# Layer-1 attention: move the second-batch value projections and query/key products in the PE order, with the matching PSUM bank waits and ScalarE evacuation order

A Trainium2 kernel in raw Bass, reviewed for correctness before it was run.

## The reference

~~~python
import numpy as np
import jax
import jax.numpy as jnp
def _softmax(x, axis=-1):
    return jax.nn.softmax(x, axis=axis)
def _gelu(x):
    return jax.nn.gelu(x, approximate=True)
def _silu(x):
    return jax.nn.silu(x)
def _sigmoid(x):
    return jax.nn.sigmoid(x)
def _layernorm(x, axis=-1, eps=1e-05):
    m = jnp.mean(x, axis=axis, keepdims=True)
    v = jnp.var(x, axis=axis, keepdims=True)
    return (x - m) / jnp.sqrt(v + eps)
def _scatter_add(tgt, idx, src, axis=0):
    return tgt.at[idx].add(src)
def _segment_sum(src, seg, n):
    return jax.ops.segment_sum(src, seg, n)
kernel_name = 'mk_adaln_d2_jaxref_r8_f7acf5'
def setup_inputs(seed: int=0):
    np.random.seed(seed)
    _w = jnp.asarray
    def _L0_attn_setup():
        import jax, jax.numpy as jnp
        import numpy as np
        B, T, C = (8, 256, 256)
        HEAD = 256
        key = jax.random.key(seed)
        ks = jax.random.split(key, 4)
        s = 1.0 / np.sqrt(C)
        return {'x': jax.random.normal(ks[0], (B, T, C), dtype=jnp.float32), 'Wq': jax.random.normal(ks[1], (C, HEAD), dtype=jnp.float32) * s, 'bq': jnp.zeros((HEAD,), dtype=jnp.float32), 'Wk': jax.random.normal(ks[2], (C, HEAD), dtype=jnp.float32) * s, 'bk': jnp.zeros((HEAD,), dtype=jnp.float32), 'Wv': jax.random.normal(ks[3], (C, HEAD), dtype=jnp.float32) * s, 'bv': jnp.zeros((HEAD,), dtype=jnp.float32)}
    _L0_attn_in = _L0_attn_setup()
    def _L0_ffn_setup():
        import jax, jax.numpy as jnp
        import numpy as np
        H = 256
        E = 64
        I = 64
        SI = 64
        TOP_K = 8
        B, T = (2, 64)
        key = jax.random.key(seed)
        ks = jax.random.split(key, 8)
        s = 0.02
        return {'h': jax.random.normal(ks[0], (B, T, H), jnp.float32), 'gate_w': jax.random.normal(ks[1], (E, H), jnp.float32) * s, 'gu_w': jax.random.normal(ks[2], (E, 2 * I, H), jnp.float32) * s, 'dp_w': jax.random.normal(ks[3], (E, H, I), jnp.float32) * s, 'sh_gate_w': jax.random.normal(ks[4], (SI, H), jnp.float32) * s, 'sh_up_w': jax.random.normal(ks[5], (SI, H), jnp.float32) * s, 'sh_down_w': jax.random.normal(ks[6], (H, SI), jnp.float32) * s, 'sh_gate1_w': jax.random.normal(ks[7], (1, H), jnp.float32) * s}
    _L0_ffn_in = _L0_ffn_setup()
    _L0_c = _w((lambda *s: np.random.randn(*s).astype(np.float32) * 0.05)(2, 256))
    _L0_wmod = _w((lambda *s: np.random.randn(*s).astype(np.float32) * 0.05)(256, 6 * 256) * 256 ** (-0.5))
    def _L1_attn_setup():
        import jax, jax.numpy as jnp
        import numpy as np
        B, S, D_IN = (4, 256, 256)
        D_OUT, NUM_HEADS = (256, 16)
        HEAD_DIM = D_OUT // NUM_HEADS
        key = jax.random.key(seed)
        ks = jax.random.split(key, 6)
        s = 0.02
        return {'x': jax.random.normal(ks[0], (B, S, D_IN), dtype=jnp.float32), 'W_query': jax.random.normal(ks[1], (D_IN, D_OUT), dtype=jnp.float32) * s, 'W_key': jax.random.normal(ks[2], (D_IN, D_OUT), dtype=jnp.float32) * s, 'W_value': jax.random.normal(ks[3], (D_IN, D_OUT), dtype=jnp.float32) * s, 'W_out': jax.random.normal(ks[4], (D_OUT, D_OUT), dtype=jnp.float32) * s, 'b_out': jax.random.normal(ks[5], (D_OUT,), dtype=jnp.float32) * s}
    _L1_attn_in = _L1_attn_setup()
    def _L1_ffn_setup():
        import jax, jax.numpy as jnp
        import numpy as np
        HIDDEN = 256
        INTER = 1024
        RETRIEVAL = 128
        NUM_EXPERTS = 512
        NUM_KEYS = 64
        TOP_K = 8
        B, S = (4, 256)
        key = jax.random.key(seed)
        ks = jax.random.split(key, 8)
        sc = 0.02
        return {'hidden_states': jax.random.normal(ks[0], (B, S, HIDDEN), jnp.float32), 'W_q': jax.random.normal(ks[1], (HIDDEN, RETRIEVAL), jnp.float32) * sc, 'keys': jax.random.normal(ks[2], (2, RETRIEVAL // 2, NUM_KEYS), jnp.float32) * sc, 'down_embed': jax.random.normal(ks[3], (NUM_EXPERTS, HIDDEN), jnp.float32) * sc, 'up_embed': jax.random.normal(ks[4], (NUM_EXPERTS, HIDDEN), jnp.float32) * sc, 'gate_w': jax.random.normal(ks[5], (HIDDEN, INTER), jnp.float32) * sc, 'up_w': jax.random.normal(ks[6], (HIDDEN, INTER), jnp.float32) * sc, 'down_w': jax.random.normal(ks[7], (INTER, HIDDEN), jnp.float32) * sc}
    _L1_ffn_in = _L1_ffn_setup()
    _L1_c = _w((lambda *s: np.random.randn(*s).astype(np.float32) * 0.05)(2, 256))
    _L1_wmod = _w((lambda *s: np.random.randn(*s).astype(np.float32) * 0.05)(256, 6 * 256) * 256 ** (-0.5))
    _d = {'L0_attn_x': _L0_attn_in['x'], 'L0_attn_Wq': _L0_attn_in['Wq'], 'L0_attn_bq': _L0_attn_in['bq'], 'L0_attn_Wk': _L0_attn_in['Wk'], 'L0_attn_bk': _L0_attn_in['bk'], 'L0_attn_Wv': _L0_attn_in['Wv'], 'L0_attn_bv': _L0_attn_in['bv'], 'L0_ffn_gate_w': _L0_ffn_in['gate_w'], 'L0_ffn_gu_w': _L0_ffn_in['gu_w'], 'L0_ffn_dp_w': _L0_ffn_in['dp_w'], 'L0_ffn_sh_gate_w': _L0_ffn_in['sh_gate_w'], 'L0_ffn_sh_up_w': _L0_ffn_in['sh_up_w'], 'L0_ffn_sh_down_w': _L0_ffn_in['sh_down_w'], 'L0_ffn_sh_gate1_w': _L0_ffn_in['sh_gate1_w'], 'L0_c': _L0_c, 'L0_wmod': _L0_wmod, 'L1_attn_W_query': _L1_attn_in['W_query'], 'L1_attn_W_key': _L1_attn_in['W_key'], 'L1_attn_W_value': _L1_attn_in['W_value'], 'L1_attn_W_out': _L1_attn_in['W_out'], 'L1_attn_b_out': _L1_attn_in['b_out'], 'L1_ffn_W_q': _L1_ffn_in['W_q'], 'L1_ffn_keys': _L1_ffn_in['keys'], 'L1_ffn_down_embed': _L1_ffn_in['down_embed'], 'L1_ffn_up_embed': _L1_ffn_in['up_embed'], 'L1_ffn_gate_w': _L1_ffn_in['gate_w'], 'L1_ffn_up_w': _L1_ffn_in['up_w'], 'L1_ffn_down_w': _L1_ffn_in['down_w'], 'L1_c': _L1_c, 'L1_wmod': _L1_wmod}
    _x0 = _d['L0_attn_x']
    _d['L0_attn_x'] = jax.random.normal(jax.random.fold_in(jax.random.key(seed), 1), (2, 1024, 256), dtype=_x0.dtype)
    del _x0
    return _d
def reference(L0_attn_x, L0_attn_Wq, L0_attn_bq, L0_attn_Wk, L0_attn_bk, L0_attn_Wv, L0_attn_bv, L0_ffn_gate_w, L0_ffn_gu_w, L0_ffn_dp_w, L0_ffn_sh_gate_w, L0_ffn_sh_up_w, L0_ffn_sh_down_w, L0_ffn_sh_gate1_w, L0_c, L0_wmod, L1_attn_W_query, L1_attn_W_key, L1_attn_W_value, L1_attn_W_out, L1_attn_b_out, L1_ffn_W_q, L1_ffn_keys, L1_ffn_down_embed, L1_ffn_up_embed, L1_ffn_gate_w, L1_ffn_up_w, L1_ffn_down_w, L1_c, L1_wmod):
    def _L0_attn_ref(x, Wq, bq, Wk, bk, Wv, bv):
        import jax, jax.numpy as jnp
        import numpy as np
        B, T, C = (8, 256, 256)
        HEAD = 256
        q = jnp.einsum('btc,ch->bth', x, Wq) + bq
        k = jnp.einsum('btc,ch->bth', x, Wk) + bk
        v = jnp.einsum('btc,ch->bth', x, Wv) + bv
        scale = jnp.asarray(HEAD, x.dtype) ** (-0.5)
        w = jnp.einsum('bqh,bkh->bqk', q, k) * scale
        t = x.shape[1]
        causal = jnp.tril(jnp.ones((t, t), dtype=bool))
        w = jnp.where(causal, w, -jnp.inf)
        w = jax.nn.softmax(w, axis=-1)
        out = jnp.einsum('bqk,bkh->bqh', w, v)
        return out
    def _L0_ffn_ref(h, gate_w, gu_w, dp_w, sh_gate_w, sh_up_w, sh_down_w, sh_gate1_w):
        import jax, jax.numpy as jnp
        import numpy as np
        H = 256
        E = 64
        I = 64
        SI = 64
        TOP_K = 8
        B, T = (2, 64)
        Bb, Tt, Hh = h.shape
        x = h.reshape(Bb * Tt, Hh)
        N = x.shape[0]
        logits = x @ gate_w.T
        topv, topi = jax.lax.top_k(logits, TOP_K)
        rw = jax.nn.softmax(topv.astype(jnp.float32), axis=-1).astype(x.dtype)
        W = jnp.zeros((N, E), x.dtype).at[jnp.arange(N)[:, None], topi].set(rw)
        gu = jnp.einsum('nh,eih->nei', x, gu_w)
        gate, up = (gu[..., :I], gu[..., I:])
        inter = jax.nn.silu(gate) * up
        inter_w = inter * W[:, :, None]
        out = jnp.einsum('nei,ehi->nh', inter_w, dp_w)
        sh_inter = jax.nn.silu(x @ sh_gate_w.T) * (x @ sh_up_w.T)
        sh_out = sh_inter @ sh_down_w.T
        sh_g = jax.nn.sigmoid(x @ sh_gate1_w.T)
        out = out + sh_g * sh_out
        return out.reshape(Bb, Tt, Hh)
    def _L1_attn_ref(x, W_query, W_key, W_value, W_out, b_out):
        import jax, jax.numpy as jnp
        import numpy as np
        B, S, D_IN = (4, 256, 256)
        D_OUT, NUM_HEADS = (256, 16)
        HEAD_DIM = D_OUT // NUM_HEADS
        b, n, _ = x.shape
        q = (x @ W_query).reshape(b, n, NUM_HEADS, HEAD_DIM).transpose(0, 2, 1, 3)
        k = (x @ W_key).reshape(b, n, NUM_HEADS, HEAD_DIM).transpose(0, 2, 1, 3)
        v = (x @ W_value).reshape(b, n, NUM_HEADS, HEAD_DIM).transpose(0, 2, 1, 3)
        scores = jnp.einsum('bhqd,bhkd->bhqk', q, k)
        causal = jnp.triu(jnp.ones((n, n), dtype=bool), k=1)
        scores = jnp.where(causal, -jnp.inf, scores)
        attn = jax.nn.softmax(scores / jnp.sqrt(jnp.float32(HEAD_DIM)), axis=-1)
        ctx = jnp.einsum('bhqk,bhkd->bhqd', attn, v)
        ctx = ctx.transpose(0, 2, 1, 3).reshape(b, n, D_OUT)
        return ctx @ W_out + b_out
    def _L1_ffn_ref(hidden_states, W_q, keys, down_embed, up_embed, gate_w, up_w, down_w):
        import jax, jax.numpy as jnp
        import numpy as np
        HIDDEN = 256
        INTER = 1024
        RETRIEVAL = 128
        NUM_EXPERTS = 512
        NUM_KEYS = 64
        TOP_K = 8
        B, S = (4, 256)
        b, s, h = hidden_states.shape
        n = b * s
        queries = (hidden_states @ W_q).reshape(2, n, RETRIEVAL // 2)
        routing = jnp.einsum('tnd,tdk->tnk', queries, keys)
        scores2, idx2 = jax.lax.top_k(routing, TOP_K)
        sx, sy = (scores2[0], scores2[1])
        ix, iy = (idx2[0], idx2[1])
        all_scores = (sx[:, :, None] + sy[:, None, :]).reshape(n, TOP_K * TOP_K)
        all_idx = (ix[:, :, None] * NUM_KEYS + iy[:, None, :]).reshape(n, TOP_K * TOP_K)
        scores, pk = jax.lax.top_k(all_scores, TOP_K)
        indices = jnp.take_along_axis(all_idx, pk, axis=-1)
        de = down_embed[indices]
        ue = up_embed[indices]
        x = hidden_states.reshape(n, h)
        ew = jnp.einsum('nh,nkh->nk', x, de)
        ew = jax.nn.silu(ew) * jax.nn.softmax(scores, axis=-1)
        experts_states = jnp.einsum('nk,nkh->nh', ew, ue).reshape(b, s, h)
        mlp = jax.nn.silu(x @ gate_w) * (x @ up_w) @ down_w
        return mlp.reshape(b, s, h) + experts_states
    x = L0_attn_x
    mod = (_silu(L0_c) @ L0_wmod).reshape(L0_c.shape[0], 6, 1, -1)
    sa, ca, ga, sb, cb, gb = (mod[:, 0], mod[:, 1], mod[:, 2], mod[:, 3], mod[:, 4], mod[:, 5])
    ga = (2 * (ga >= 0) - 1) * jnp.maximum(jnp.abs(ga), 0.25)
    gb = (2 * (gb >= 0) - 1) * jnp.maximum(jnp.abs(gb), 0.25)
    h = _layernorm(x, axis=-1) * (1 + ca) + sa
    x = x + ga * _L0_attn_ref(h, L0_attn_Wq, L0_attn_bq, L0_attn_Wk, L0_attn_bk, L0_attn_Wv, L0_attn_bv)
    h = _layernorm(x, axis=-1) * (1 + cb) + sb
    x = x + gb * _L0_ffn_ref(h, L0_ffn_gate_w, L0_ffn_gu_w, L0_ffn_dp_w, L0_ffn_sh_gate_w, L0_ffn_sh_up_w, L0_ffn_sh_down_w, L0_ffn_sh_gate1_w)
    mod = (_silu(L1_c) @ L1_wmod).reshape(L1_c.shape[0], 6, 1, -1)
    sa, ca, ga, sb, cb, gb = (mod[:, 0], mod[:, 1], mod[:, 2], mod[:, 3], mod[:, 4], mod[:, 5])
    ga = (2 * (ga >= 0) - 1) * jnp.maximum(jnp.abs(ga), 0.25)
    gb = (2 * (gb >= 0) - 1) * jnp.maximum(jnp.abs(gb), 0.25)
    h = _layernorm(x, axis=-1) * (1 + ca) + sa
    x = x + ga * _L1_attn_ref(h, L1_attn_W_query, L1_attn_W_key, L1_attn_W_value, L1_attn_W_out, L1_attn_b_out)
    h = _layernorm(x, axis=-1) * (1 + cb) + sb
    x = x + gb * _L1_ffn_ref(h, L1_ffn_W_q, L1_ffn_keys, L1_ffn_down_embed, L1_ffn_up_embed, L1_ffn_gate_w, L1_ffn_up_w, L1_ffn_down_w)
    return x
_drawn_inputs = setup_inputs
def setup_inputs(seed=0):
    import zlib
    import numpy as np
    out = dict(_drawn_inputs(seed))
    spreads = {'L0_attn_bq': (0.0, 0.8), 'L0_attn_bk': (0.0, 2.0), 'L0_attn_bv': (0.0, 0.337)}
    factors = {'L0_ffn_gate_w': 8.0,
     'L0_ffn_gu_w': 8.0,
     'L0_ffn_dp_w': 8.0,
     'L0_ffn_sh_gate_w': 8.0,
     'L0_ffn_sh_up_w': 8.0,
     'L0_ffn_sh_down_w': 8.0,
     'L0_ffn_sh_gate1_w': 8.0,
     'L1_attn_W_query': 8.0,
     'L1_attn_W_key': 8.0,
     'L1_attn_W_value': 8.0,
     'L1_attn_W_out': 8.0,
     'L1_attn_b_out': 8.0,
     'L1_ffn_W_q': 64.0,
     'L1_ffn_keys': 64.0,
     'L1_ffn_down_embed': 30.288,
     'L1_ffn_up_embed': 27.44,
     'L1_ffn_gate_w': 6.764,
     'L1_ffn_up_w': 6.688,
     'L1_ffn_down_w': 6.679,
     'L1_c': 5.408,
     'L1_wmod': 5.619}
    for name, (base, spread) in spreads.items():
        noise = np.random.default_rng([zlib.crc32(name.encode()), seed]).standard_normal(out[name].shape)
        drawn = base * np.exp(spread * noise) if base else spread * noise
        out[name] = jnp.asarray(drawn.astype(out[name].dtype))
    for name, factor in factors.items():
        out[name] = (out[name] * factor).astype(out[name].dtype)
    return out
~~~

## The kernel before

This version passed the check below.

Parts that the change does not touch are left out, as marked.

~~~python
from contextlib import ExitStack
import concourse.bass as bass
from concourse import mybir
F32 = mybir.dt.float32
F32R = mybir.dt.float32r
BF16 = mybir.dt.bfloat16
U32 = mybir.dt.uint32
ALU = mybir.AluOpType
ACT = mybir.ActivationFunctionType
AX = mybir.AxisListType
P = 128
BATCH, SEQ, D = 2, 1024, 256
T = BATCH * SEQ
NT = T // P
TB = SEQ // P
KC = D // P
GW = 512
NG = T // GW
GB = SEQ // GW
EPS = 1e-5
E0, I0, TOPK = 64, 64, 8
PAIRS0 = E0 // 2 + 1
HEADS, HD = 16, 16
INTER = 1024
PAIRS1 = INTER // P
R1, NKEY, NEXP = 128, 64, 512
NA = NEXP // NKEY
SHIFT_A, SCALE_A, GATE_A, SHIFT_B, SCALE_B, GATE_B = range(6)
HQ = 4
MASKED = -1.0e30
REPLACED = -3.0e38
C_ID, C_MS, C_MT, C_BLK, C_IOTA, C_RANK, C_SEL, C_SELR = 0, 128, 256, 384, 392, 456, 464, 976
C_N = 1104
# ... lines 34 to 44 left out
def build(nc, a):
    ctx = ExitStack()
    held = []
    def sem(name):
        held.append(nc.alloc_semaphore(name=name))
# ... lines 50 to 54 left out
    def sb(stack, name, shape, dt=F32):
        return stack.enter_context(nc.sbuf_tensor(name, shape, dt))
    with ctx:
        wt_dram = nc.dram_tensor("router_weights_t", (2 * PAIRS0, T), F32, kind="Internal").ap()
        qk_dram = nc.dram_tensor("qk_parts", (2, 3, BATCH * D, SEQ), BF16, kind="Internal").ap()
        ps = ctx.enter_context(nc.psum_tensor("ps", [P, 8, GW], F32))
        consts = sb(ctx, "consts", [P, C_N])
        cbf = sb(ctx, "cbf", [P, 384], BF16)
        x_tok = sb(ctx, "x_tok", [P, NT, D])
        h_t = sb(ctx, "h_t", [P, KC, T])
        h_hi = sb(ctx, "h_hi", [P, KC, T], F32R)
        h_lo = sb(ctx, "h_lo", [P, KC, T], F32R)
# ... lines 67 to 109 left out
        def ln_modulate(layer, shift, scale, g, bank):
            for c in range(KC):
                last = nc.scalar.activation(h_t[:, c, g * GW:(g + 1) * GW], ps[:, bank + c, :], ACT.Identity,
                                            bias=mod_col(layer, shift, c, g // GB),
                                            scale=mod_col(layer, scale, c, g // GB))
# ... lines 115 to 121 left out
        def low_h(pool, g, s_split):
            cols = slice(g * GW, (g + 1) * GW)
            pool.wait_ge(s_split, g + 1)
            return nc.gpsimd.tensor_tensor(h_lo[:, :, cols], h_t[:, :, cols], h_hi[:, :, cols].bitcast(F32),
                                           ALU.subtract)
        def chain(name, engine):
# ... lines 128 to 158 left out
        def ffn(tag, layer, pairs, w_ap, weighted, raw_in, homes, side=None, prepare=None, kept_out=None,
                ahead=None, tail=None, front=None, s_wst=None):
            with ExitStack() as st:
                S = lambda n: sem(f"{tag}_{n}")
                units = 2 * pairs
                W = 3 * D
# ... lines 165 to 178 left out
                HEAD, LAG = 6, 3
# ... lines 180 to 491 left out
        raw_in_moe = [sem(f"d_raw{i}") for i in range(3)]
        wqkv1 = sb(ctx, "wqkv1", [P, 3, KC, D])
        with ExitStack() as st:
            E2 = E0 + 2
# ... lines 496 to 511 left out
            probs = wmod[:, :, :].rearrange("p k n -> p (k n)").rearrange("p (a n) -> p a n", a=3)
            probs_t = h_t[:, :, SEQ:]
            mx = sb(st, "mx", [P, NT])
            nmx = sb(st, "nmx", [P, NT])
# ... lines 516 to 702 left out
            T_BANK = (0, 2, 4, 4)
            L_BANK = (6, 7, 6, 7)
            BACK_BANK = (4, 5, 5, 7)
            LAST, HELD = "down 0", "down 1"
            def pt_count(t):
                return t + len([u for u in hi_blocks if u < t]) + 1
            def front_sync(sp, at):
# ... lines 710 to 712 left out
                if at == 0:
# ... lines 714 to 716 left out
                    for n, w in enumerate(("wq1", "wk1", "wv1")):
                        sp.dma_start(wqkv1[:, n], a[w].rearrange("(k p) n -> p k n", p=P)).then_inc(s_w1, 16)
                    sp.wait_ge(s_pt, pt_count(NT - 1) + 1)
                    sp.dma_start(wmod[:, :, :], a["wmod1"].rearrange("(k p) n -> p k n", p=P)).then_inc(s_wmod1, 16)
# ... lines 721 to 726 left out
            def front_tensor(pe, u):
# ... lines 728 to 772 left out
                def logits(g):
# ... lines 774 to 778 left out
                    for i in range(4):
                        t = 4 * g + i
                        for k in range(KC):
                            last = nc.tensor.matmul(ps[:, L_BANK[g], i * E2:(i + 1) * E2],
                                                    h_t[:, k, t * P:(t + 1) * P], gw[:, k, :],
                                                    start=k == 0, stop=k == KC - 1)
                    last.then_inc(s_lg, 1)
# ... lines 786 to 1015 left out
        NU = BATCH * HEADS
        NV = NU // HQ
        KR = 6 * HD
        KM = KR + 3
        STORED = 16 * 2 * HQ
# ... lines 1021 to 1030 left out
        def normed(g, link, halves=range(KC)):
            cols = slice(g * GW, (g + 1) * GW)
            for k in halves:
                last = nc.vector.reciprocal(h_t[:, k, cols], zb[:, k, cols].bitcast(F32))
            link(last)
            for k in halves:
                last = nc.vector.tensor_tensor(h_t[:, k, cols], cxt[:, k, cols].bitcast(F32), h_t[:, k, cols],
                                               ALU.mult)
            return last
        with ExitStack() as vst:
            vs = sb(vst, "v_ones", [P, NU, TB, 2 * HD])
            qk = sb(vst, "qk", [P, 2, 2 * HQ, SEQ], BF16)
            qk_t = h_t[:, :, :].bitcast(BF16).rearrange("p k (s h n) -> p (k s) h n", s=1, h=HQ)
            qs = [qk[:, 0, 0:HQ, :], qk[:, 0, HQ:, :], qk_t[:, 0]]
            ks = [qk[:, 1, 0:HQ, :], qk[:, 1, HQ:, :], qk_t[:, 1]]
            mparts = sb(vst, "mparts", [P, 3 * HQ * TB], BF16)
            mrow = sb(vst, "mrow", [3 * HQ * TB, P], BF16)
            parts = sb(vst, "parts", [P, 4, 3, GW], BF16)
            part1, part2, part3 = [parts[:, :, n, :] for n in range(3)]
            causal = sb(vst, "causal", [P, SEQ])
            qk_in = [sem(f"f_qk{i}") for i in range(3)]
            s_sts = [sem(f"e_st{i}") for i in range(4)]
            def load_qk(sp, v):
                slot = v % 3
                rows = qk_dram.rearrange("w n (u d) t -> w n d u t", d=HD)
                for r, n in ((0, 3), (3, 2), (5, 1)):
                    for i in range(n):
                        at = slice(r + i, KR, 6)
                        sp.dma_start(qs[slot][at, :, :],
                                     rows[0, i, :, v * HQ:(v + 1) * HQ, :]).then_inc(qk_in[slot], 16)
                        sp.dma_start(ks[slot][at, :, :],
                                     rows[1, 3 - n, :, v * HQ:(v + 1) * HQ, :]).then_inc(qk_in[slot], 16)
            rest = rzb0[:, :, :].rearrange("p k (r n) -> p (k r) n", n=GW)
            s_ln, s_lnt, s_h, s_proj, s_vp, s_p1, s_rest, s_p2, s_p3, s_v, s_ones = [sem(f"e_{n}") for n in
                ("ln", "lnt", "h", "proj", "vproj", "p1", "rest", "p2", "p3", "v", "ones")]
            NJ = 4 * NG
            def projected(j):
                b, n = divmod(j, 4 * GB)
                m, n = divmod(n, 2 * GB)
                return b * GB + n // 2, n % 2, m
            v_tile = lambda t: vs[:, (t // TB) * HEADS:(t // TB + 1) * HEADS, t % TB, 0:HD]
            v_bank = lambda t: ps[:, 6 + (t % 4) // 2 if t < NT // BATCH else 2 + (t % TB) // 2,
                                  (t % 2) * D:(t % 2 + 1) * D].rearrange("p (h d) -> p h d", h=HEADS)
            with ExitStack() as st:
                tiles = [(0, j) for j in range(4)] + [(1, j) for j in range(8)]
                NTI = len(tiles)
                STEPS = NTI * HQ
                LAG = 2
                EARLY, LATE_ROWS, LEAD = 2, 3, 9
                entries = []
                for v in range(NV + 1):
                    for n in range(HQ * TB):
                        if v < NV:
                            entries.append((v, n))
                        if v and n == (LATE_ROWS if v > 1 else 0):
                            entries.append((v - 1, HQ * TB))
                place = {e: n for n, e in enumerate(entries)}
                ahead = place[0, HQ * TB] + 1 + EARLY
                due = [min(len(entries), ahead + (at * 3 + min(h, 2) + 1) * (HQ * TB + 1) // (3 * NTI)
                           + min(LEAD, at * LEAD // NTI)) for at in range(NV * NTI) for h in range(HQ)]
                p_pre = xn[:, :, :].rearrange("p (r a) d -> p r (a d)", a=2)
                p_post = rzb0[:, :, :].rearrange("p k (r n) -> p (k r) n", n=GW)
                diagonal = [n for n, (g, j) in enumerate(tiles) if j >= 4 * g]
                def p_tiles(at):
                    n = (at % 3) * HQ
                    return p_pre[:, n:n + HQ, :] if n < 8 else p_post
                def p_tile(at, h):
                    n = (at % 3) * HQ + h
                    return p_pre[:, n, :] if n < 8 else p_post[:, n - 8, :]
                hmax = sb(st, "hmax", [P, 2, HQ * TB])
                hrest = sb(st, "hrest", [P, HQ * TB])
                masked = sb(st, "masked", [P, 2, SEQ])
                s_si, s_mx, s_dch, s_mp, s_rows, s_st, s_exp, s_av, s_cx, s_fill, s_msk = [sem(f"f_{n}") for n in
                    ("s", "mx", "dve", "mp", "rows", "st", "exp", "av", "cx", "fill", "msk")]
                s_cst = [sem("f_cst0"), sem("f_cst1")]
                s_bank = [0, 6]
                ST, AV = 2, 5
                VP = NT // BATCH // 2
                def product_at(at):
                    n = at - 2 - 2 * VP
                    return (8 + n // 2, n % 2) if 0 <= n < 16 else None
                def remainder_at(at):
                    n = at - 6 - 2 * VP
                    return 8 + n // 2 if 0 <= n < 16 and n % 2 == 0 else None
                def width(n):
                    g, j = tiles[n]
                    return (4 * g + 4 - max(4 * g, j)) * P
                with nc.Block() as block:
                    @block.sync
                    def _(sp):
                        def rows(v):
                            slot = v % 3
                            sp.wait_ge(s_mx, place[v, HQ * TB] + 1)
                            sp.dma_start(qs[slot][KR:KM, :, :].rearrange("p h (i q) -> p (h i) q", q=P),
                                         mrow[:, :]).then_inc(s_rows, 16)
                        def store(v):
                            b = v // (NV // BATCH)
                            sp.wait_ge(s_cx, 2 * (v + 1))
                            for h in range(HQ):
                                u = (v * HQ + h) % HEADS
                                at = slice((u % TB) * HD, (u % TB + 1) * HD)
                                k = u // TB
                                for dst, r in ((cxt, 32 * h), (zb, 32 * h + HD)):
                                    sp.dma_start(dst[at, k, b * SEQ:(b + 1) * SEQ].bitcast(F32),
                                                 cx[r:r + HD, v % 2, :]).then_inc(s_cst[v % 2], 16)
                        for j in range(NJ):
                            g, w, m = projected(j)
                            b, col = g // GB, (g % GB) * GW
                            if j == 4:
                                for i in range(4):
                                    sp.wait_ge(s_sts[i], 16)
                                load_qk(sp, 0)
                            if j == 8:
                                load_qk(sp, 1)
                            sp.wait_ge(s_p3, j + 1)
                            sp.dma_start(qk_dram[w, :, b * D + m * P:b * D + (m + 1) * P, col:col + GW]
                                         .rearrange("n p c -> p n c"), parts[:, j % 4]).then_inc(s_sts[j % 4], 16)
                        sp.wait_ge(s_proj, NJ)
                        rows(0)
                        for i in range(4):
                            sp.wait_ge(s_sts[i], 16 * 2)
                        load_qk(sp, 2)
                        sp.dma_start(wo[:, :, :], a["wo1"].rearrange("(k p) n -> p k n", p=P)).then_inc(s_wo, 16)
                        sp.dma_start(bo[:, :], a["bo1"]).then_inc(s_wo, 16)
                        for v in range(NV):
                            if v and v + 2 < NV:
                                if v + 2 == NV // BATCH:
                                    for i in range(4):
                                        sp.wait_ge(s_sts[i], 16 * NG)
                                sp.wait_ge(s_st, v * STEPS)
                                load_qk(sp, v + 2)
                            if v:
                                store(v - 1)
                            if v + 1 < NV:
                                rows(v + 1)
                        sp.wait_ge(s_cx, 2 * NV - 1)
                        store_last(sp, 0)
                    @block.gpsimd
                    def _(pool):
                        ln_pool(pool, 2, range(GB, NG))
                        for j in range(NJ):
                            pool.wait_ge(s_p2, j + 1)
                            if j >= 4:
                                pool.wait_ge(s_sts[j % 4], 16 * (j // 4))
                            nc.gpsimd.tensor_tensor(part3[:, j % 4, :], rest[:, j % 4, :], part2[:, j % 4, :],
                                                    ALU.subtract).then_inc(s_p3, 1)
                            if j == 7:
                                nc.gpsimd.memset(vs[:, :, :, HD:], 1.0).then_inc(s_ones, 1)
                            if j == 11:
                                pool.wait_ge(s_p3, j + 1)
                                nc.gpsimd.memset(ks[0][KR:KM, :, :], 1.0).then_inc(s_ones, 1)
                                pool.wait_ge(s_ones, 2)
                        pool.wait_ge(s_proj, NJ)
                        pool.wait_ge(s_p3, NJ)
                        for v in range(NV):
                            for n in diagonal:
                                at = v * NTI + n
                                pool.wait_ge(s_exp, (at + 1) * HQ)
                                here = p_tiles(at)[:, :, 0:P]
                                nc.gpsimd.affine_select(here, here, pattern=[[0, HQ], [1, P]], base=0,
                                                        channel_multiplier=-1, compare_op=ALU.is_ge,
                                                        fill=0.0).then_inc(s_msk, 1)
                                if v == 0 and n in diagonal[2:4]:
                                    other = 1 + diagonal[2:4].index(n)
                                    pool.wait_ge(s_msk, diagonal.index(n) + 1)
                                    nc.gpsimd.memset(ks[other][KR:KM, :, :], 1.0).then_inc(s_fill, 1)
                                    pool.wait_ge(s_fill, other)
                    @block.tensor
                    def _(pe):
                        def max_item(v, n):
                            at = place[v, n]
                            bank = s_bank[at % 2]
                            if at == 0:
                                pe.wait_ge(s_h, NG - 1)
                                pe.wait_ge(s_v, NT // BATCH)
                            if at >= 2:
                                pe.wait_ge(s_mx, at - 1)
                            if n == HQ * TB:
                                pe.wait_ge(s_mp, v + 1)
                                nc.tensor.transpose(ps[0:3 * HQ * TB, bank, 0:64].bitcast(BF16), mparts[:, :],
                                                    ident_b).then_inc(s_si, 1)
                                return
                            if n == 0:
                                pe.wait_ge(qk_in[v % 3], 12 * 16 * (v // 3 + 1))
                            h, i = divmod(n, TB)
                            k = (i + 1) * P
                            for lo in range(0, k, GW):
                                wd = min(GW, k - lo)
                                out = ps[:, bank + lo // GW, 0:wd]
                                last = nc.tensor.matmul(out, qs[v % 3][0:KR, h, i * P:(i + 1) * P],
                                                        ks[v % 3][0:KR, h, lo:lo + wd], start=True, stop=True)
                            last.then_inc(s_si, 1)
                        def st_tile(v, n, h):
                            g, j = tiles[n]
                            q0 = max(4 * g, j)
                            wd = width(n)
                            s = (v * NTI + n) * HQ + h
                            if n == 0 and h == 0:
                                pe.wait_ge(s_rows, 16 * (v + 1))
                            if s == 0:
                                pe.wait_ge(s_rest, NJ)
                                pe.wait_ge(s_ones, 2)
                            if s in (STEPS, 2 * STEPS):
                                pe.wait_ge(s_fill, s // STEPS)
                            if s >= 3:
                                pe.wait_ge(s_exp, s - 2)
                            out = ps[:, ST + s % 3, 0:wd]
                            last = nc.tensor.matmul(out, ks[v % 3][0:KM, h, j * P:(j + 1) * P],
                                                    qs[v % 3][0:KM, h, q0 * P:q0 * P + wd], start=True, stop=True)
                            last.then_inc(s_st, 1)
                        def av_tiles(at):
                            v, n = divmod(at, NTI)
                            g, j = tiles[n]
                            off = (max(4 * g, j) - 4 * g) * P
                            if j == 0 and at:
                                pe.wait_ge(s_cx, 2 * v + g)
                            if n in diagonal:
                                pe.wait_ge(s_msk, v * len(diagonal) + diagonal.index(n) + 1)
                            else:
                                pe.wait_ge(s_exp, (at + 1) * HQ)
                            for h in range(HQ):
                                last = nc.tensor.matmul(ps[32 * h:32 * h + 32, AV, off:GW], vs[:, v * HQ + h, j, :],
                                                        p_tile(at, h)[:, 0:GW - off],
                                                        start=j == 0, stop=j == 4 * g + 3)
                            last.then_inc(s_av, 1)
                        def transposed(g):
                            if g >= GB:
                                pe.wait_ge(s_ln, g - GB + 1)
                            if g >= 2:
                                pe.wait_ge(s_h, g - 1)
                            ln_transposes(g, 0).then_inc(s_lnt, 1)
                        def product(j, k):
                            g, w, m = projected(j)
                            if k == 0 and g and j % 2 == 0:
                                pe.wait_ge(s_h, g)
                            if k == 0 and 8 <= j < 12:
                                pe.wait_ge(s_v, NT // BATCH + 2 * (j - 8) + 2)
                            elif k == 0 and j >= 4:
                                pe.wait_ge(s_rest, j - 3)
                            ins = nc.tensor.matmul(ps[:, 2 + j % 4, :], wqkv1[:, w, k, m * P:(m + 1) * P],
                                                   h_t[:, k, g * GW:(g + 1) * GW], start=k == 0, stop=k == KC - 1)
                            if k == KC - 1:
                                ins.then_inc(s_proj, 1)
                        def valued_late(p, i):
                            t = NT // BATCH + 2 * p + i
                            if i == 0:
                                pe.wait_ge(s_rest, p + 5)
                            for k in range(KC):
                                last = nc.tensor.matmul(ps[:, 2 + p, i * D:(i + 1) * D], h_t[:, k, t * P:(t + 1) * P],
                                                        wqkv1[:, 2, k, :], start=k == 0, stop=k == KC - 1)
                            if i == 1:
                                last.then_inc(s_vp, 1)
                        def valued(g):
                            if g:
                                pe.wait_ge(s_h, g)
                            for m in range(2):
                                if g:
                                    pe.wait_ge(s_v, 4 * (g - 1) + 2 * m + 2)
                                for i in range(2):
                                    t = 4 * g + 2 * m + i
                                    for k in range(KC):
                                        last = nc.tensor.matmul(ps[:, 6 + m, i * D:(i + 1) * D],
                                                                h_t[:, k, t * P:(t + 1) * P], wqkv1[:, 2, k, :],
                                                                start=k == 0, stop=k == KC - 1)
                                last.then_inc(s_vp, 1)
                        for g in range(GB):
                            transposed(g + 1)
                            for j in range(4 * g, 4 * g + 4):
                                for k in range(KC):
                                    product(j, k)
                        transposed(NG - 1)
                        for g in range(GB):
                            valued(g)
                        done = ahead
                        for n, e in enumerate(entries[0:ahead]):
                            max_item(*e)
                            if 2 <= n < 2 + 2 * VP:
                                valued_late((n - 2) // 2, n % 2)
                            if product_at(n):
                                product(*product_at(n))
                        for at in range(NV * NTI):
                            v, n = divmod(at, NTI)
                            for h in range(HQ):
                                st_tile(v, n, h)
                                for e in entries[done:due[at * HQ + h]]:
                                    max_item(*e)
                                done = max(done, due[at * HQ + h])
                            if at >= LAG:
                                av_tiles(at - LAG)
                        for at in range(NV * NTI - LAG, NV * NTI):
                            av_tiles(at)
                    @block.scalar
                    def _(act):
                        def context(v, g):
                            act.wait_ge(s_av, v * NTI + (4 if g == 0 else NTI))
                            if g == 0 and v >= 2:
                                act.wait_ge(s_cst[v % 2], STORED * (v // 2))
                            nc.scalar.copy(cx[:, v % 2, g * GW:(g + 1) * GW], ps[:, AV, :]).then_inc(s_cx, 1)
                        def modulate(g):
                            act.wait_ge(s_lnt, g)
                            ln_modulate(1, SHIFT_A, SCALE_A, g, 0).then_inc(s_h, 1)
                        def first(j):
                            act.wait_ge(s_proj, j + 1)
                            if j >= 4:
                                act.wait_ge(s_sts[j % 4], 16 * (j // 4))
                            nc.scalar.copy(part1[:, j % 4, :], ps[:, 2 + j % 4, :]).then_inc(s_p1, 1)
                        def second(j):
                            act.wait_ge(s_rest, j + 1)
                            nc.scalar.copy(part2[:, j % 4, :], rest[:, j % 4, :]).then_inc(s_p2, 1)
                        def split(g):
                            for j in range(4 * g, 4 * g + 4):
                                first(j)
                                if j % 4:
                                    second(j - 1)
                            second(4 * g + 3)
                        def values_out(g):
                            for t in range(4 * g, 4 * g + 4):
                                act.wait_ge(s_vp, 2 * g + (t % 4) // 2 + 1)
                                nc.scalar.copy(v_tile(t), v_bank(t)).then_inc(s_v, 1)
                        modulate(1)
                        split(0)
                        modulate(2)
                        split(1)
                        modulate(3)
                        for g in range(NG):
                            values_out(g)
                        split(2)
                        split(3)
                        act.wait_ge(s_p3, NJ)
                        for at in range(NV * NTI):
                            v, n = divmod(at, NTI)
                            w = width(n)
                            if n == LAG and v:
                                context(v - 1, 1)
                            if n == LAG + 4:
                                context(v, 0)
                            if at >= 3:
                                act.wait_ge(s_av, at - 2)
                            for h in range(HQ):
                                s = at * HQ + h
                                act.wait_ge(s_st, s + 1)
                                nc.scalar.activation(p_tile(at, h)[:, 0:w], ps[:, ST + s % 3, 0:w], ACT.Exp,
                                                     scale=HD ** -0.5).then_inc(s_exp, 1)
                        context(NV - 1, 1)
                    @block.vector
                    def _(dve):
                        def maximum(v, n):
                            at = place[v, n]
                            bank = s_bank[at % 2]
                            dve.wait_ge(s_si, at + 1)
                            if n == HQ * TB:
                                if v:
                                    dve.wait_ge(s_rows, 16 * v)
                                nc.vector.tensor_copy(mrow[:, :], ps[0:3 * HQ * TB, bank, 0:64].bitcast(BF16))\
                                    .then_inc(s_mx, 1)
                                return
                            i = n % TB
                            k = (i + 1) * P
                            if at >= 2:
                                dve.wait_ge(s_mx, at - 1)
                            nc.vector.tensor_tensor_reduce(
                                masked[:, at % 2, 0:k], ps[:, bank:bank + 2, :].rearrange("p a n -> p (a n)")[:, 0:k],
                                causal[:, SEQ - k:SEQ], 1.0, REPLACED, ALU.add, ALU.max,
                                accum_out=hmax[:, v % 2, n:n + 1]).then_inc(s_mx, 1)
                        def minus_max(v):
                            m = hmax[:, v % 2, :]
                            part = [mparts[:, n * HQ * TB:(n + 1) * HQ * TB] for n in range(3)]
                            def link(ins, k):
                                ins.then_inc(s_dch, 1)
                                dve.wait_ge(s_dch, 3 * v + k + 1)
                            dve.wait_ge(s_mx, place[v, HQ * TB - 1] + 1)
                            if v:
                                dve.wait_ge(s_si, place[v - 1, HQ * TB] + 1)
                            link(nc.vector.tensor_scalar(part[0], m, -1.0, None, ALU.mult), 0)
                            link(nc.vector.scalar_tensor_tensor(hrest[:, :], m, -1.0, part[0], ALU.mult, ALU.subtract), 1)
                            link(nc.vector.tensor_copy(part[1], hrest[:, :]), 2)
                            nc.vector.tensor_tensor(part[2], hrest[:, :], part[1], ALU.subtract).then_inc(s_mp, 1)
                        def remainder(j):
                            dve.wait_ge(s_p1, j + 1)
                            if j >= 4:
                                dve.wait_ge(s_p3, j - 3)
                            nc.vector.tensor_tensor(rest[:, j % 4, :], ps[:, 2 + j % 4, :], part1[:, j % 4, :],
                                                    ALU.subtract).then_inc(s_rest, 1)
                        e_link = chain("e_dve", dve)
                        for g in range(GB, NG):
                            ln_stats(g, e_link)
                        for g in range(GB, NG):
                            ln_rows(dve, g, s_ln, 2)
                        for j in range(4 * GB):
                            remainder(j)
                        nc.vector.memset(causal[:, 0:SEQ - P], 0.0)
                        e_link(nc.vector.tensor_copy(causal[:, SEQ - P:SEQ], mask_s))
                        for v, n in entries:
                            maximum(v, n)
                            if remainder_at(place[v, n]):
                                remainder(remainder_at(place[v, n]))
                            if n == HQ * TB - 1:
                                minus_max(v)
# ... lines 1429 to 1441 left out
        with ExitStack() as keep:
            de = sb(keep, "de_t", [P, KC, NEXP])
            ue = sb(keep, "ue", [P, NEXP // P, D])
            SELW = C_SELR + P - C_SEL
# ... lines 1446 to 1454 left out
            with ExitStack() as mid:
# ... lines 1456 to 1487 left out
                ROUTE, RANK = 3, 12
                S_BANK = (6, 7, 4, 5)
# ... lines 1490 to 1501 left out
                def front_tensor(pe, u):
                    def projected(g, bank):
                        for m in range(KC):
                            for k in range(KC):
                                last = nc.tensor.matmul(ps[:, bank + m, :], wo[:, k, m * P:(m + 1) * P],
                                                        h_t[:, k, g * GW:(g + 1) * GW], start=k == 0, stop=k == KC - 1)
                        last.then_inc(s_o, 1)
                    def back(g, bank):
# ... lines 1510 to 1520 left out
                    def query(g, bank):
                        pe.wait_ge(s_h, g + 1)
                        for k in range(KC):
                            last = nc.tensor.matmul(ps[:, bank, :], wq[:, k, :], h_t[:, k, g * GW:(g + 1) * GW],
                                                    start=k == 0, stop=k == KC - 1)
                        last.then_inc(s_q, 1)
# ... lines 1527 to 1555 left out
                def front_down(pe, n):
# ... lines 1557 to 1564 left out
                    if n == 0:
                        pe.wait_ge(s_h, NG)
                        for k in range(KC):
                            last = nc.tensor.matmul(ps[:, 5, :], wq[:, k, :], h_t[:, k, (NG - 1) * GW:],
                                                    start=k == 0, stop=k == KC - 1)
                        last.then_inc(s_q, 1)
# ... lines 1571 to 1762 left out
                i_homes = {"silu": rzb0[:, :, :].rearrange("p k n -> p (k n)")[:, 0:3 * GW]
                           .rearrange("p (s n) -> p s n", n=GW),
                           "prod": wqkv1[:, :, :, :].rearrange("p w k n -> p w (k n)")}
                s_prep = sem("i_prepared")
                def prepare(pool, k):
# ... lines 1768 to 1782 left out
                ffn("i", 1, PAIRS1, a["mlp"], False, raw_in_mlp, i_homes, side=(route_act, route_dve, ranks),
                    prepare=prepare, kept_out=h_t,
                    front={"sync": front_sync, "tensor": front_tensor, "down": front_down, "scalar": front_scalar,
                           "vector": front_vector, "gpsimd": front_gpsimd})
            with ExitStack() as st:
                NE = NEXP // P
                units = NE * NG
                LATE = 2
                ROWS = NA + NKEY + 1
                NP = 2 * NG
# ... lines 1793 to 1798 left out
                out_t = sb(st, "exp_out_t", [P, 2, KC, GW])
                mlp_t = h_t
                s_ut, s_uhi, s_ulo, s_ex, s_px, s_pe, s_fm, s_far = [sem(f"j_{n}") for n in
                    ("ut", "uhi", "ulo", "ex", "px", "pe", "fm", "far")]
                s_sc, s_silu, s_cf, s_chi, s_clo, s_up, s_oe, s_tr, s_add, s_store = [sem(f"j_{n}") for n in
                    ("sc", "silu", "cf", "chi", "clo", "up", "oe", "tr", "add", "store")]
                FAR = 4
# ... lines 1806 to 2074 left out
def kernel(**inputs):
# ... lines 2076 to 2079 left out
    aps = {k: nc.dram_tensor(f"in_{k}", v.shape, F32, kind="ExternalInput").ap() for k, v in arrays.items()}
    aps["out"] = nc.dram_tensor("out_x", (BATCH, SEQ, D), F32, kind="ExternalOutput").ap()
# ... lines 2082 to 2085 left out
~~~

## The change

The change starts the second batch's query/key products eight entries earlier in the row-maximum stream by taking the four late value projections out of their path. Two projections run right after the first batch's values, in banks 2 and 3. The other two run around the first row-maximum transpose in banks 4 and 5, once the last products have left those banks, and they fill PE time there. ScalarE copies the last four value tiles after `split(3)`, and the third score tile waits for `s_v` before it reuses bank 4.

~~~diff
--- before.py
+++ after.py
@@ -1104,14 +1104,13 @@
                     ("s", "mx", "dve", "mp", "rows", "st", "exp", "av", "cx", "fill", "msk")]
                 s_cst = [sem("f_cst0"), sem("f_cst1")]
                 s_bank = [0, 6]
                 ST, AV = 2, 5
-                VP = NT // BATCH // 2
                 def product_at(at):
-                    n = at - 2 - 2 * VP
+                    n = at - 2
                     return (8 + n // 2, n % 2) if 0 <= n < 16 else None
                 def remainder_at(at):
-                    n = at - 6 - 2 * VP
+                    n = at - 6
                     return 8 + n // 2 if 0 <= n < 16 and n % 2 == 0 else None
                 def width(n):
                     g, j = tiles[n]
                     return (4 * g + 4 - max(4 * g, j)) * P
@@ -1229,8 +1228,10 @@
                                 pe.wait_ge(s_rows, 16 * (v + 1))
                             if s == 0:
                                 pe.wait_ge(s_rest, NJ)
                                 pe.wait_ge(s_ones, 2)
+                            if s == 2:
+                                pe.wait_ge(s_v, NT)
                             if s in (STEPS, 2 * STEPS):
                                 pe.wait_ge(s_fill, s // STEPS)
                             if s >= 3:
                                 pe.wait_ge(s_exp, s - 2)
@@ -1262,25 +1263,25 @@
                         def product(j, k):
                             g, w, m = projected(j)
                             if k == 0 and g and j % 2 == 0:
                                 pe.wait_ge(s_h, g)
-                            if k == 0 and 8 <= j < 12:
+                            if k == 0 and 8 <= j < 10:
                                 pe.wait_ge(s_v, NT // BATCH + 2 * (j - 8) + 2)
                             elif k == 0 and j >= 4:
                                 pe.wait_ge(s_rest, j - 3)
                             ins = nc.tensor.matmul(ps[:, 2 + j % 4, :], wqkv1[:, w, k, m * P:(m + 1) * P],
                                                    h_t[:, k, g * GW:(g + 1) * GW], start=k == 0, stop=k == KC - 1)
                             if k == KC - 1:
                                 ins.then_inc(s_proj, 1)
-                        def valued_late(p, i):
-                            t = NT // BATCH + 2 * p + i
-                            if i == 0:
-                                pe.wait_ge(s_rest, p + 5)
-                            for k in range(KC):
-                                last = nc.tensor.matmul(ps[:, 2 + p, i * D:(i + 1) * D], h_t[:, k, t * P:(t + 1) * P],
-                                                        wqkv1[:, 2, k, :], start=k == 0, stop=k == KC - 1)
-                            if i == 1:
-                                last.then_inc(s_vp, 1)
+                        def valued_late(p, banked):
+                            pe.wait_ge(s_rest, banked)
+                            for i in range(2):
+                                t = NT // BATCH + 2 * p + i
+                                for k in range(KC):
+                                    last = nc.tensor.matmul(ps[:, 2 + p, i * D:(i + 1) * D],
+                                                            h_t[:, k, t * P:(t + 1) * P], wqkv1[:, 2, k, :],
+                                                            start=k == 0, stop=k == KC - 1)
+                            last.then_inc(s_vp, 1)
                         def valued(g):
                             if g:
                                 pe.wait_ge(s_h, g)
                             for m in range(2):
@@ -1300,13 +1301,17 @@
                                     product(j, k)
                         transposed(NG - 1)
                         for g in range(GB):
                             valued(g)
+                        for p in range(2):
+                            valued_late(p, 5 + p)
                         done = ahead
                         for n, e in enumerate(entries[0:ahead]):
+                            if n == place[0, HQ * TB]:
+                                valued_late(2, 8 + 7)
                             max_item(*e)
-                            if 2 <= n < 2 + 2 * VP:
-                                valued_late((n - 2) // 2, n % 2)
+                            if n == place[0, HQ * TB]:
+                                valued_late(3, 8 + 8)
                             if product_at(n):
                                 product(*product_at(n))
                         for at in range(NV * NTI):
                             v, n = divmod(at, NTI)
@@ -1351,12 +1356,13 @@
                         split(0)
                         modulate(2)
                         split(1)
                         modulate(3)
-                        for g in range(NG):
+                        for g in range(NG - 1):
                             values_out(g)
                         split(2)
                         split(3)
+                        values_out(NG - 1)
                         act.wait_ge(s_p3, NJ)
                         for at in range(NV * NTI):
                             v, n = divmod(at, NTI)
                             w = width(n)
~~~

## The check

The check is the build for the chip, then a run in the instruction-level simulator with its race detector on. The run must end, and the outputs must be finite and agree with the reference within bounds. The ways it can end:

A. it passes
B. a data race: two accesses to the same memory (SBUF, PSUM or DRAM) that nothing orders, a PSUM bank conflict among them
C. a semaphore race: a wait that different increments can meet, or an increment or clear that is not ordered with a wait and can change what the wait sees
D. deadlock or hang: instructions wait on each other for ever, whether the build finds the cycle, the simulator stops, or the run times out
E. NaN or inf turns up in an output or on the way
F. wrong values: finite, but they differ from the reference by more than the check allows
G. a read of memory that was never written or still holds another tile's data, or an access out of bounds
H. the build refuses the kernel: no space, an operand or instruction that the hardware rules do not allow, or a check of the builder such as low-precision accumulation
I. the chip stops the program with an error

## The review, before the run

Numbers used: `NT=16`, `TB=8`, `NJ=16`, `HQ*TB=32`. `entries` puts (0,0..31) at 0..31, (1,0) at 32 and (0,32) at 33. So `place[0, HQ*TB]` is 33 and `ahead` is 36.

**PSUM banks 2 to 5.**
- `valued_late(0, 5)` takes bank 2 after remainder 4, and `valued_late(1, 6)` takes bank 3 after remainder 5. Safe.
- Products 8 and 9 wait for `s_v` 10 and 12, so tiles 8..11 have left banks 2 and 3.
- Products 10 and 11 now wait for `s_rest` 7 and 8, the last readers of banks 4 and 5. Products 12..15 wait for 9..12. Safe.
- `valued_late(2, 15)` follows remainder 14 (bank 4), and `valued_late(3, 16)` follows remainder 15 (bank 5). Safe.
- Score tiles 0 and 1 (banks 2, 3) are covered by `s_rest >= NJ`. Tile 2 (bank 4) is covered by the new `pe.wait_ge(s_v, NT)`. Bank 5 is first reused by `av_tiles(0)`, whose exps follow `values_out(3)` on ScalarE.

**Inputs of the early projections.** Tiles 8..11 are group 2 of `h_t`. They no longer sit behind `max_item`'s `s_h` wait of 3. `transposed(NG - 1)` already waited for `s_h >= 2`, which is `modulate(2)`. Tiles 12..15 come after `s_h >= 3`. Safe.

**Progress.**
- `s_vp` reaches 6 before the entries loop, which satisfies `values_out(2)`. Counts 7 and 8 come at entry 33.
- `remainder_at` yields j = 8..15 at entries 6, 8, ..., 20. The matching products finish at entries 3, 5, ..., 17.
- ScalarE reaches `values_out(3)` after `split(3)`, which needs only work up to entry 20.
- PE's wait for 15 at entry 33 is met by then, and score tile 2 waits only for work already issued. No cycle was found.

**`h_t` as the third query/key slot.** This place deserves the least trust. `qk_t = h_t[:, :, :].bitcast(BF16)...` makes slot 2 the whole of `h_t`: `qs[2]` is `h_t[:, 0]` and `ks[2]` is `h_t[:, 1]`. `load_qk(sp, 2)` DMAs into partitions 0..95 over every column of both.

The sync queue guards that load with three things:
- `sp.wait_ge(s_proj, NJ)`, which covers PE only through the last query/key product.
- The wait inside `rows(0)`, `s_mx >= place[0, HQ*TB] + 1 = 34`.
- `s_sts >= 32`, which covers the DRAM stores only.

Before the change, all late value matmuls were issued at entries 2..9. That is ahead of the transpose at entry 33, so the chain PE `s_si`, DVE copy, `s_mx` 34 also proved that they had finished reading `h_t`. `valued_late(2, 8 + 7)` keeps that property, since it precedes `max_item(*e)`.

`valued_late(3, 8 + 8)` comes after the transpose. Its four matmuls read `h_t[:, k, t*P:(t+1)*P]` for t = 14 and 15, columns 1792..2047 on all partitions. The transpose alone raises `s_si` to 34. DVE copies `mrow` and raises `s_mx` to 34, and sync may then issue `load_qk(sp, 2)`.

These matmuls signal only through `s_vp`, then `s_v` on ScalarE. Sync waits for neither before the load. The `rows(0)` DMA is only issued, not waited for, and in any case depends on nothing later than the transpose. So PE reads and DMA writes of the same `h_t` bytes are unordered. If the DMA landed early, tiles 14 and 15 of V would also be wrong, but a race detector should report the missing order first.

**Other buffers.** The slot-2 ones memset is behind `s_exp`, hence after `values_out(3)`. `vs` value columns are written before any exp and are disjoint from the ones columns. The `rest` and `parts` ring waits are unchanged. Shapes, dtypes and accumulation flags are as before, so numerics do not move. `VP` has no remaining visible use.

Chances: A 6%, B 87%, C 1%, D 2%, E 0.5%, F 1.5%, G 1%, H 0.5%, I 0.5%.

Forecast: B

## The result

The version failed with a data race.

~~~text
RaceCondition: Single-core race (core 0)
WRITE(h_t) without proper synchronization with prior op READ(h_t) which is PE instruction #3115, but this WRITE is only synchronized with PE instructions through #3114. The current op is SDMA packets on HWDGE queue of SP (qSPDynamicHW) engines 0,1,2,3,4,5,6,7,8,9,10,11,12,13,14,15 (#263 on engine 0).
Prior Instruction I-4239 :  PE Matmult wait:S[e_rest]>=16 out=[dt.float32@ps_set+2560:[[4096, 128], [1, 256]]] in=[dt.float32@wqkv1_set+1024:[[1536, 128], [1, 256]], dt.float32@h_t_set+1792:[[4096, 128], [1, 128]]] start_tensor_calc=True stop_tensor_calc=False tile_size=(128, 128) tile_position=(0, 0) 
Current Instruction I-3678 :  SP DMACopy wait:S[e_st3]>=32 out=[dt.bfloat16@h_t_set:[[49152, 16], [1024, 4], [1, 1024]]] in=[dt.bfloat16@qk_parts_set+131072:[[1024, 16], [16384, 4], [1, 1024]]] queue=qSPDynamicHW mode=Copy oob_is_err=True cce_op=AluOpType.bypass single_packet=False ant_dge_precooked=False  update:S[f_qk2]+=16
~~~

## The repair

A later version passed the same check. Against the failing version:

~~~diff
--- before.py
+++ after.py
@@ -1140,18 +1140,19 @@
                                     sp.wait_ge(s_sts[i], 16)
                                 load_qk(sp, 0)
                             if j == 8:
                                 load_qk(sp, 1)
                             sp.wait_ge(s_p3, j + 1)
                             sp.dma_start(qk_dram[w, :, b * D + m * P:b * D + (m + 1) * P, col:col + GW]
                                          .rearrange("n p c -> p n c"), parts[:, j % 4]).then_inc(s_sts[j % 4], 16)
                         sp.wait_ge(s_proj, NJ)
                         rows(0)
+                        sp.wait_ge(s_vp, NT // 2)
                         for i in range(4):
                             sp.wait_ge(s_sts[i], 16 * 2)
                         load_qk(sp, 2)
                         sp.dma_start(wo[:, :, :], a["wo1"].rearrange("(k p) n -> p k n", p=P)).then_inc(s_wo, 16)
                         sp.dma_start(bo[:, :], a["bo1"]).then_inc(s_wo, 16)
                         for v in range(NV):
                             if v and v + 2 < NV:
                                 if v + 2 == NV // BATCH:
                                     for i in range(4):
@@ -1173,18 +1174,19 @@
                                 pool.wait_ge(s_sts[j % 4], 16 * (j // 4))
                             nc.gpsimd.tensor_tensor(part3[:, j % 4, :], rest[:, j % 4, :], part2[:, j % 4, :],
                                                     ALU.subtract).then_inc(s_p3, 1)
                             if j == 7:
                                 nc.gpsimd.memset(vs[:, :, :, HD:], 1.0).then_inc(s_ones, 1)
                             if j == 11:
                                 pool.wait_ge(s_p3, j + 1)
                                 nc.gpsimd.memset(ks[0][KR:KM, :, :], 1.0).then_inc(s_ones, 1)
                                 pool.wait_ge(s_ones, 2)
+                        pool.wait_ge(s_vp, NT // 2)
                         pool.wait_ge(s_proj, NJ)
                         pool.wait_ge(s_p3, NJ)
                         for v in range(NV):
                             for n in diagonal:
                                 at = v * NTI + n
                                 pool.wait_ge(s_exp, (at + 1) * HQ)
                                 here = p_tiles(at)[:, :, 0:P]
                                 nc.gpsimd.affine_select(here, here, pattern=[[0, HQ], [1, P]], base=0,
                                                         channel_multiplier=-1, compare_op=ALU.is_ge,
~~~

## Which parts matter

Each of these was run through the same check:

- only the part of the repair at lines 1149 to 1149 (from `for i in range(4):`) of the failing version: passed the check
- only the part of the repair at lines 1182 to 1182 (from `pool.wait_ge(s_proj, NJ)`) of the failing version: failed with a data race, as before

## Why

**The two sides.** The reported read is a PE matmul into `ps` at 2560. That is 5 × 512, bank 5, columns 0..255. One operand is `wqkv1` at 1024, which is w = 2, k = 0. Its other operand is `h_t` at 1792 = 14 × 128, so t = 14, k = 0. With its wait `S[e_rest]>=16`, this is the first matmul of `valued_late(3, 8 + 8)`.

The reported write is an SP DMA into `h_t` seen as BF16, from offset 0. The partition step is 49152 = 6 × 8192, so it writes every sixth partition, 16 of them. Each gets 4 × 1024 elements, the whole k = 0 row. The source offset 131072 = 8 × 16 × 1024 is row group u = 8, which is v = 2. It updates `S[f_qk2]`. This is the first DMA of `load_qk(sp, 2)`. Slot 2 lies in `h_t`, because `qk_t` is `h_t[:, :, :].bitcast(BF16)` rearranged. The write covers the columns that the matmul reads.

**What orders them.** After the j loop, whose `s_p3` waits reach no further than PE's entry 20, the load stands on the sync queue behind three things:
- `sp.wait_ge(s_proj, NJ)` counts only the query/key products, the last of which is issued at entry 17.
- `rows(0)` waits for `s_mx` of 34. That is DVE's copy at entry 33, which in turn waits for the PE transpose.
- The `s_sts` waits cover the stores from `parts` to DRAM. The message shows the last of them, `S[e_st3]>=32`.

The latest PE point that any of these proves is the transpose. In PE order at entry 33, `valued_late(2, 8 + 7)` comes first, then `max_item(*e)`, then `valued_late(3, 8 + 8)`. So tiles 12 and 13 are covered and tiles 14 and 15 are not. The message says the same: ordered through #3114, while the read is #3115. That #3114 is the transpose follows from code order; the message does not print it.

In the version before, `valued_late` ran at entries 2..9, ahead of the transpose. The `s_mx` wait therefore covered those reads without naming them, and so did the `s_proj` wait, whose last product then came at entry 25. The change moved one reader past both the transpose and the last product.

**The repair.** `sp.wait_ge(s_vp, NT // 2)` waits for 8. `valued(0)` and `valued(1)` raise `s_vp` by two each, and the four `valued_late` calls by one each, so 8 is the total. No smaller set of matmuls can meet it. The last increment sits on the last matmul of `valued_late(3, …)`. Alone, this line passed the check, and it orders the actual reads before the actual writes, so it is a cure.

It adds no cycle. It stands after the `rows(0)` DMA that score tile 0 needs, and all stores of the j loop have been issued before it. PE reaches its eighth increment before any score tile.

`pool.wait_ge(s_vp, NT // 2)` has nothing to do with this fault. Alone it failed as before, and the sync line passed without it. The gpsimd memset of slot 2's ones rows, also in `h_t`, already waits for `s_exp`. ScalarE raises `s_exp` only after `values_out(NG - 1)`, which waited for `s_vp` of 8.

**Not settled.** The tool names one pair. By the code, all four matmuls of `valued_late(3, …)` and all twelve DMAs of the load lacked the order. Putting `valued_late(3, …)` ahead of the transpose should also restore it (not run). What the pool wait was added for is not shown.

## On a chip

The Trainium skill's "Trainium Architecture — The Big Picture" calls unsynchronised concurrent access to the same memory a real hazard, so on a chip the load could overwrite `h_t` under the matmuls and spoil value tiles 14 and 15. By the code, the four matmuls directly follow the transpose and only have to finish reading before a DVE copy, the sync queue's waits and a DMA's start are all done, so in practice they may usually win. No timing or chip run is shown.

## The review in hindsight

The review named the fault, the pair of accesses and the letter. The deciding step was to ask, for the buffer that is used again, what each wait ahead of the load proves: the `s_proj` wait, which covers PE only through the last query/key product, and then `s_mx` of 34, which reaches no further than the transpose. It then placed the two moved calls on either side of that transpose and found that only `valued_late(2, 8 + 7)` stays covered. The tool's t = 14 read and its limit of #3114 match this.

Its statement that the slot-2 ones memset "is behind `s_exp`, hence after `values_out(3)`" is also borne out: the sync wait alone passed, without the pool wait. No real flaw shows in the steps that the runs test.

## What to carry to other kernels

When a change moves a reader later in an engine's order, list every later writer of that buffer, aliases through `bitcast` and `rearrange` included, and find the last instruction of the reader's engine that the writer's waits prove finished. A wait may cover a reader merely because the reader stood ahead of some other signalled instruction, and that cover can be lost without any edit to the waiting engine. Prefer a wait on a semaphore that the reads themselves raise, at a count that cannot be met before the last of them, as the `s_vp` wait of 8 does here, and check that the new wait closes no cycle.
